# A change to a kernel

A Trainium2 kernel in raw Bass. Each change is traced through the code before it is run; then its result is given, and at the end why.

## The kernel

This version passes the check below. Parts that the changes do not touch are left out, as marked.

~~~python
from contextlib import ExitStack
import concourse.bass as bass
from concourse import mybir
P = 128
F32 = mybir.dt.float32
BF16 = mybir.dt.bfloat16
U32 = mybir.dt.uint32
I32 = mybir.dt.int32
ALU = mybir.AluOpType
ACT = mybir.ActivationFunctionType
X_AXIS = mybir.AxisListType.X
S = 512
TT = S // P
E = 128
H = 16
D = E // H
G = 4
HG = H // G
VW = 32
PARTS = 3
STACK = PARTS * PARTS * D
MAXROW = 96
SCALE = float(D) ** -0.5
# ... lines 24 to 28 left out
class LoopCounts:
    made = 0
    def __init__(self, eng, number):
        self.eng, self.number = eng, number
        LoopCounts.made += 1
        self.name = f"loop{LoopCounts.made}"
        self.due = eng.alloc_register(f"{self.name}_due")
        self.multiples = {}
    def multiple(self, scale):
        if scale not in self.multiples:
            self.multiples[scale] = self.eng.alloc_register(f"{self.name}_times{scale}")
            self.eng.reg_mul(self.multiples[scale], self.number, scale)
        return self.multiples[scale]
    def free(self):
        for register in (self.due, *self.multiples.values()):
            self.eng.free_register(register)
class Batch:
    def __init__(self, loop, scale=1, offset=0):
        self.loop, self.scale, self.offset = loop, scale, offset
    def __add__(self, n):
        return Batch(self.loop, self.scale, self.offset + n)
    def __sub__(self, n):
        return self + -n
    def __mul__(self, n):
        return Batch(self.loop, self.scale * n, self.offset * n)
    __radd__, __rmul__ = __add__, __mul__
def value(n):
    if not isinstance(n, Batch):
        return n
    scaled = n.loop.number if n.scale == 1 else n.loop.multiple(n.scale)
    if not n.offset:
        return scaled
    n.loop.eng.reg_add(n.loop.due, scaled, n.offset)
    return n.loop.due
def held(eng, n):
    if isinstance(n, Batch):
        eng.nop(nofuse=True)
def at(b):
    return b.loop.number + b.offset if isinstance(b, Batch) else b
def over_batches(eng, first, end, body):
    with eng.Fori(first, end - 1, 2) as number:
        loop = LoopCounts(eng, number)
        body(Batch(loop), first)
        body(Batch(loop, offset=1), first + 1)
        loop.free()
class Mem:
    def __init__(self, nc, ctx):
        self.nc, self.ctx = nc, ctx
    def sb(self, name, shape, dt=F32):
        return self.ctx.enter_context(self.nc.sbuf_tensor(name, shape, dt))
    def sem(self, name):
        return self.ctx.enter_context(self.nc.semaphore(name))
def load_constants(nc, m, dram, NB):
    ctx = ExitStack()
# ... lines 83 to 90 stand in the diff
            nc.gpsimd.memset(m["ident_bf"][:, :], 0.0).then_inc(set_, 1)
            nc.gpsimd.memset(m["mask_rows_q"][:, :], 0.0).then_inc(set_, 1)
            nc.gpsimd.memset(m["mask_rows_k"][:, :], 0.0).then_inc(set_, 1)
            nc.gpsimd.memset(m["minus_half"][:, :], -0.5).then_inc(set_, 1)
            nc.gpsimd.memset(m["euler"][:, :], 2.718281828459045).then_inc(set_, 1)
            nc.gpsimd.iota(m["iota8"][:, :], [[1, 8]], base=0, channel_multiplier=0).then_inc(set_, 1)
            pool.wait_ge(set_, 7)
            nc.gpsimd.tensor_copy(m["expert_ids"][:, :], m["iota8"][:, :]).then_inc(set_, 1)
            for name in ("ident", "ident_bf"):
                nc.gpsimd.affine_select(out=m[name][:, :], in_=m[name][:, :], compare_op=ALU.not_equal, fill=1.0,
                                        base=0, pattern=[[-1, P]], channel_multiplier=1).then_inc(set_, 1)
            nc.gpsimd.affine_select(out=m["mask_rows_q"][:, :], in_=m["mask_rows_q"][:, :], compare_op=ALU.is_ge,
                                    fill=MASKED, base=0, pattern=[[-1, P]], channel_multiplier=1).then_inc(set_, 1)
            nc.gpsimd.affine_select(out=m["mask_rows_k"][:, :], in_=m["mask_rows_k"][:, :], compare_op=ALU.is_ge,
                                    fill=MASKED, base=0, pattern=[[1, P]], channel_multiplier=-1).then_inc(set_, 1)
            for i in range(2):
                nc.gpsimd.memset(m["v_aug"][i][:, :, :, :], 0.0).then_inc(set_, 1)
# ... lines 108 to 123 stand in the diff
                sp.dma_start(m["x"][:, b, :].rearrange("p (t e) -> p t e", t=TT),
                             dram["x"][b].rearrange("(t p) e -> p t e", p=P)).then_inc(m["x_loaded"][min(b, 2)], 16)
            sp.dma_start(m["w1"][:, :, :], dram["w1"]).then_inc(m["experts_loaded"], 16)
            sp.dma_start(m["w2"][:, :, :], dram["w2"]).then_inc(m["experts_loaded"], 16)
        @block.scalar
        def _(act):
            n = 0
            for name in ("wqk0", "wv0", "wp0", "bqk0", "wqk1", "wv1", "w_gate_e", "b2", "b1"):
                nc.scalar.dma_start(m[name][:], dram[name]).then_inc(loaded, 16)
                n += 16
            for name in ("bv0", "bp0", "bg"):
                row = dram[name]
                nc.scalar.dma_start(m[name][:], bass.AP(row.tensor, row.offset, [[0, P], [1, row.shape[-1]]])
                                    ).then_inc(loaded, 16)
                n += 16
            act.wait_ge(loaded, n)
def attention(nc, m, psum, dram, NB, layer):
    causal = layer == 0
    wqk, wv = m[f"wqk{layer}"], m[f"wv{layer}"]
    x = m["x"]
# ... lines 144 to 147 left out
    with ExitStack() as ctx:
        mem = Mem(nc, ctx)
        L = f"l{layer}_"
        sb = lambda name, shape, dt=F32: mem.sb(L + name, shape, dt)
        sem = lambda name: mem.sem(L + name)
        q_stack, k_stack, v_aug = m["q_stack"], m["k_stack"], m["v_aug"]
        probs = sb("probs", [P, PSLOTS, S])
        stats = sb("stats", [P, TT, 6])
        mean_var = sb("mean_var", [P, TT, 2])
        rstd = sb("rstd", [P, 4, TT])
        xn = sb("xn", [P, TT, E])
        xnT = sb("xnT", [P, S])
        qk_f = [sb("q_f", [P, S]), sb("k_f", [P, S])]
        qk_parts = [sb("q_parts", [P, PARTS, S], BF16), sb("k_parts", [P, PARTS, S], BF16)]
        negmax = sb("negmax", [P, 2, HG * TT])
        negmax_parts = sb("negmax_parts", [P, PARTS, HG * TT], BF16)
        negmax_rest = sb("negmax_rest", [P, HG * TT])
        negmaxT = sb("negmaxT", [PARTS * HG * TT, P], BF16)
        oT = sb("oT", [P, S])
        recip = sb("recip", [P, TT * HG])
        attn = sb("attn", [P, 2, TT, E])
        if causal:
            attnT = sb("attnT", [P, S])
            projected = sb("projected", [P, TT, E])
        x_loaded = m["x_loaded"]
        stats_done = sem("stats_done")
        ln_step = sem("ln_step")
        xn_ready = sem("xn_ready")
# ... lines 176 to 201 left out
        block = ctx.enter_context(nc.Block())
# ... lines 203 to 206 left out
        keys = lambda t: (t + 1) * P if causal else S
# ... lines 208 to 225 left out
        def runs_of(i):
            return {"p": 0 <= i + 2 < NB, "s": 0 <= i + 1 < NB, "e": 0 <= i < NB, "f": 0 <= i - 1 < NB}
# ... lines 228 to 238 left out
        def bodies(eng, body):
            for n in (-2, -1, 0, 1):
                body(n, n)
            over_batches(eng, 2, NB - 2, body)
            for n in (NB - 2, NB - 1, NB):
                body(n, n)
        @block.sync
        def _(sp):
            def stack(b, n, g):
# ... lines 248 to 251 left out
                for which, tiles in enumerate((q_stack, k_stack)):
                    for i in range(PARTS):
                        rows = tiles[n % 2][i * PARTS * D:(i + 1) * PARTS * D, g * HG:(g + 1) * HG, :]
                        base = which * PARTS * P * S + g * HG * S
                        if which == 0:
                            src = bass.AP(scratch.tensor, base + i * P * S, [[0, PARTS], [H * S, D], [1, HG * S]])
                        else:
                            src = bass.AP(scratch.tensor, base, [[P * S, PARTS], [H * S, D], [1, HG * S]])
                        sp.dma_start(rows.rearrange("p h t -> p (h t)"), src).then_inc(stacked[g], 16)
            def max_out(b, n, g):
                sp.wait_ge(negmaxT_ready, value(b * G + g + 1))
                for i in range(PARTS):
                    dst = q_stack[n % 2][MAXROW + i:MAXROW + i + 1, g * HG:(g + 1) * HG, :]
                    sp.dma_start(dst.rearrange("p h (t q) -> p (h t) q", q=P),
                                 negmaxT[i * HG * TT:(i + 1) * HG * TT, :]).then_inc(max_rows, 16)
            def body(i, n):
                r = runs_of(n)
                if r["s"]:
                    stack(i + 1, n + 1, 3)
# ... lines 271 to 275 left out
                if r["p"]:
                    for which in range(2):
# ... lines 278 to 281 left out
                        dst = bass.AP(scratch.tensor, which * PARTS * P * S, [[S, P], [P * S, PARTS], [1, S]])
                        sp.dma_start(dst, qk_parts[which][:, :, :]).then_inc(parts_out, 16)
                    stack(i + 2, n + 2, 0)
                    stack(i + 2, n + 2, 1)
                if r["s"]:
                    max_out(i + 1, n + 1, 2)
                if r["p"]:
                    stack(i + 2, n + 2, 2)
            bodies(sp, body)
        @block.gpsimd
        def _(pool):
            def layernorm(b, n):
                pool.wait_ge(stats_done, value(2 * (b + 1)))
                held(pool, b)
                if n >= 1:
                    pool.wait_ge(xn_ready, value(b))
                    held(pool, b)
                rows_normalised(nc, m, pool, b, n < 1, ln_step, mean_var, rstd, xn, x, (xnT_mm, b)).then_inc(xn_ready, 1)
            def split(b, n, which):
                f, parts = qk_f[which], qk_parts[which]
                base = 8 * b + 4 * which
# ... lines 303 to 306 left out
                nc.gpsimd.tensor_scalar(parts[:, 0, :], f[:, :], 1.0, 0.0, ALU.mult, ALU.add).then_inc(split_step, 1)
                pool.wait_ge(split_step, value(base + 1))
                nc.gpsimd.tensor_tensor(f[:, :], f[:, :], parts[:, 0, :], ALU.subtract).then_inc(split_step, 1)
                pool.wait_ge(split_step, value(base + 2))
                held(pool, b)
                nc.gpsimd.tensor_scalar(parts[:, 1, :], f[:, :], 1.0, 0.0, ALU.mult, ALU.add).then_inc(split_step, 1)
                pool.wait_ge(split_step, value(base + 3))
                nc.gpsimd.tensor_tensor(parts[:, 2, :], f[:, :], parts[:, 1, :], ALU.subtract).then_inc(split_step, 1)
            def split_max(b, n, g):
                base = 4 * (b * G + g)
                src = negmax[:, g % 2, :]
                parts, rest = negmax_parts, negmax_rest
                pool.wait_ge(max_done, value(UNITS * b + TT * HG * (g + 1)))
                if n > 0 or g > 0:
                    pool.wait_ge(negmaxT_mm, value(b * G + g))
                    pool.wait_ge(negmax_step, value(base))
                held(pool, b)
                nc.gpsimd.tensor_copy(parts[:, 0, :], src).then_inc(negmax_step, 1)
                pool.wait_ge(negmax_step, value(base + 1))
                nc.gpsimd.tensor_tensor(rest[:, :], src, parts[:, 0, :], ALU.subtract).then_inc(negmax_step, 1)
                pool.wait_ge(negmax_step, value(base + 2))
                held(pool, b)
                nc.gpsimd.tensor_copy(parts[:, 1, :], rest[:, :]).then_inc(negmax_step, 1)
                pool.wait_ge(negmax_step, value(base + 3))
                nc.gpsimd.tensor_tensor(parts[:, 2, :], rest[:, :], parts[:, 1, :], ALU.subtract).then_inc(negmax_step, 1)
# ... lines 332 to 347 left out
        def _(pe):
            def scores_for_max(b, n, g, t, j):
# ... lines 350 to 357 left out
                last = nc.tensor.matmul(bank[:, 0:keys(t)], q_stack[n % 2][0:MAXROW, h, t * P:(t + 1) * P],
                                        k_stack[n % 2][0:MAXROW, h, 0:keys(t)], start=True, stop=not causal)
# ... lines 360 to 363 left out
            def scores_for_exp(b, n, g, t, j):
# ... lines 365 to 368 left out
                if t == 0 and j == 0:
                    pe.wait_ge(max_rows, value(16 * PARTS * (b * G + g + 1)))
                if n > 0 or taken > 0:
                    pe.wait_ge(exp_done, value(UNITS * b + taken))
                last = nc.tensor.matmul(bank[:, first(t):S], k_stack[n % 2][:, h, t * P:(t + 1) * P],
                                        q_stack[n % 2][:, h, first(t):S], start=True, stop=not causal)
# ... lines 375 to 390 left out
            def use_misc(use, n_use):
                kind, b, k = use
                if kind == "xnT":
                    pe.wait_ge(xn_ready, value(b + 1))
# ... lines 395 to 449 left out
        def _(act):
            def exp(b, n, quad, j):
# ... lines 452 to 456 left out
                nc.scalar.activation(probs[:, u % PSLOTS, c0:S], st_bank[bank_of(u)[0]][:, c0:S], ACT.Exp,
                                     scale=SCALE).then_inc(exp_done, 1)
            def read_misc(use, n_use):
# ... lines 460 to 466 left out
                if kind == "qk":
# ... lines 468 to 470 left out
                    bias = m["bqk0"][:, k:k + 1] if layer == 0 else 0.0
                    nc.scalar.activation(qk_f[k][:, :], misc[:, :], ACT.Identity, bias=bias).then_inc(qk_ready, 1)
                if kind == "max":
                    act.wait_ge(negmaxT_mm, value(b * G + k + 1))
                    if n_use > 0 or k > 0:
                        act.wait_ge(max_rows, value(16 * PARTS * (b * G + k)))
                    rows = PARTS * HG * TT
                    nc.scalar.copy(negmaxT[:, :], misc_bf[0:rows, 0:P]).then_inc(negmaxT_ready, 1)
# ... lines 479 to 505 left out
        def _(dve):
            def layernorm_stats(b, n):
                if layer == 0:
                    dve.wait_ge(x_loaded[min(n, 2)], 16 * (1 if n < 2 else NB - 2))
# ... lines 510 to 519 left out
            def read_misc(use, n_use):
                kind, b, k = use
                if kind == "v":
# ... lines 523 to 526 left out
                    src = misc[:, :].rearrange("p (t h d) -> p t h d", t=TT, h=H)
                    if layer == 0:
                        bias = m["bv0"][:, :].rearrange("p (h d) -> p h d", h=H)
# ... lines 530 to 532 left out
                    else:
                        nc.vector.tensor_copy(v, src).then_inc(v_ready, 1)
                if kind == "out":
# ... lines 536 to 541 left out
                    nc.vector.reciprocal(r, o[:, :, :, D]).then_inc(norm_step, 1)
# ... lines 543 to 546 left out
                    nc.vector.tensor_tensor(out, o[:, :, :, 0:D], r.unsqueeze(3).broadcast_to([P, TT, HG, D]),
                                            ALU.mult).then_inc(norm_step, 1)
                    if k == G - 1 and not causal:
                        dve.wait_ge(norm_step, value(done + 2))
                        nc.vector.tensor_tensor(x[:, at(b), :], x[:, at(b), :],
                                                attn[:, n_use % 2, :, :].rearrange("p t e -> p (t e)"),
                                                ALU.add).then_inc(x_done, 1)
                if kind == "proj":
# ... lines 555 to 557 left out
                    bias = m["bp0"][:, :].unsqueeze(1).broadcast_to([P, TT, E])
                    nc.vector.tensor_tensor(projected[:, :, :], misc[:, :].rearrange("p (t e) -> p t e", t=TT),
                                            bias, ALU.add).then_inc(biased, 1)
                    dve.wait_ge(biased, value(b + 1))
                    nc.vector.tensor_tensor(x[:, at(b), :], x[:, at(b), :], projected[:, :, :].rearrange("p t e -> p (t e)"),
                                            ALU.add).then_inc(x_done, 1)
# ... lines 564 to 576 left out
HID = 352
CHUNKS = [(c, min(P, HID - c)) for c in range(0, HID, P)]
BLOCK = 16
LN_STEPS = 8
def rows_normalised(nc, m, pool, b, first, step, var_mean, rstd, dst, x, free):
    base = LN_STEPS * b
    var, r, t, neg_mean = (rstd[:, k, :] for k in range(4))
    nc.gpsimd.tensor_scalar(var, var_mean[:, :, 1], EPS, 1.0, ALU.add, ALU.mult).then_inc(step, 1)
    nc.gpsimd.tensor_scalar(neg_mean, var_mean[:, :, 0], -1.0, 0.0, ALU.mult, ALU.add).then_inc(step, 1)
    pool.wait_ge(step, value(base + 2))
    nc.gpsimd.tensor_tensor(r, var, m["minus_half"][:, 0:TT], ALU.pow).then_inc(step, 1)
    pool.wait_ge(step, value(base + 3))
    nc.gpsimd.tensor_tensor(t, r, r, ALU.mult).then_inc(step, 1)
    pool.wait_ge(step, value(base + 4))
    nc.gpsimd.tensor_tensor(t, t, var, ALU.mult).then_inc(step, 1)
    pool.wait_ge(step, value(base + 5))
    held(pool, b)
    nc.gpsimd.tensor_scalar(t, t, -0.5, 1.5, ALU.mult, ALU.add).then_inc(step, 1)
    pool.wait_ge(step, value(base + 6))
    nc.gpsimd.tensor_tensor(r, r, t, ALU.mult).then_inc(step, 1)
    pool.wait_ge(step, value(base + 7))
    if not first:
        pool.wait_ge(free[0], value(free[1]))
    along_rows = lambda a: a.unsqueeze(2).broadcast_to([P, TT, E])
    nc.gpsimd.tensor_tensor(dst[:, :, :], x[:, at(b), :].rearrange("p (t e) -> p t e", t=TT), along_rows(neg_mean),
                            ALU.add).then_inc(step, 1)
    pool.wait_ge(step, value(base + 8))
    last = nc.gpsimd.tensor_tensor(dst[:, :, :], dst[:, :, :], along_rows(r), ALU.mult)
    return last
def row_statistics(nc, dve, b, first, stats, mean_var, x, stats_done, ln_step):
    if not first:
        dve.wait_ge(ln_step, value(LN_STEPS * b))
        dve.wait_ge(stats_done, value(2 * b))
    for t in range(TT):
        last = nc.vector.bn_stats(stats[:, t, :], x[:, at(b), t * E:(t + 1) * E])
    last.then_inc(stats_done, 1)
    dve.wait_ge(stats_done, value(2 * b + 1))
    held(dve, b)
    for t in range(TT):
        last = nc.vector.bn_aggr(mean_var[:, t, :], stats[:, t, :])
    last.then_inc(stats_done, 1)
def moe(nc, m, psum, dram, NB):
# ... lines 619 to 624 left out
    with ExitStack() as ctx:
        mem = Mem(nc, ctx)
        sb = lambda name, shape, dt=F32: mem.sb("moe_" + name, shape, dt)
        sem = lambda name: mem.sem("moe_" + name)
        w1, w2, w_loaded = m["w1"], m["w2"], m["experts_loaded"]
        stats, mean_var = sb("stats", [P, TT, 6]), sb("mean_var", [P, TT, 2])
        rstd, xn = sb("rstd", [P, 4, TT]), sb("xn", [P, TT, E])
        xnT = [sb(f"xnT{i}", [P, S]) for i in range(2)]
        hT = sb("hT", [P, NH, S])
        logits, top = sb("logits", [P, TT, NE]), sb("top", [P, TT, 8])
        top_at, chosen = sb("top_at", [P, TT, 8], U32), sb("chosen", [P, TT, 2])
# ... lines 636 to 639 left out
        weightsT = [sb(f"weightsT{i}", [NE, S]) for i in range(2)]
        stats_done, ln_step, xn_ready = sem("stats_done"), sem("ln_step"), sem("xn_ready")
# ... lines 642 to 649 left out
        GS, NY = 10, NE + 1
        block = ctx.enter_context(nc.Block())
        def bodies(eng, body):
            body(-1, -1)
            body(0, 0)
            over_batches(eng, 1, NB - 1, body)
            body(NB - 1, NB - 1)
        @block.gpsimd
        def _(pool):
            def body(i, n):
                if n + 1 < NB:
                    b, nb = i + 1, n + 1
                    pool.wait_ge(stats_done, value(2 * (b + 1)))
                    held(pool, b)
                    if nb >= 1:
                        pool.wait_ge(xn_ready, value(b))
                        held(pool, b)
                    rows_normalised(nc, m, pool, b, nb < 1, ln_step, mean_var, rstd, xn, x, (xnT_mm, b)
                                    ).then_inc(xn_ready, 1)
# ... lines 669 to 674 left out
        def _(pe):
# ... lines 676 to 703 left out
            def prepare(b, n, at):
                if at == AT_XT:
                    pe.wait_ge(xn_ready, value(b + 1))
                    if n >= 1:
                        pe.wait_ge(xnT_ready, value(b))
                    for t in range(TT):
                        last = nc.tensor.transpose(misc[:, t * P:(t + 1) * P], xn[:, t, :], ident[:, :])
# ... lines 711 to 724 left out
            def body(i, n):
                for u in range(NU + LAG):
# ... lines 727 to 730 left out
                    if n + 1 < NB:
# ... lines 732 to 736 left out
        def _(act):
            def body(i, n):
                for u in range(NU):
                    if n >= 0:
# ... lines 741 to 743 left out
                        nc.scalar.activation(hT[:, u % NH, :], h_bank[u % NH][:, :], ACT.Gelu,
                                             bias=m["b1"][:, u:u + 1]).then_inc(h_ready, 1)
                    if n + 1 < NB and u == AT_XT:
# ... lines 747 to 751 left out
                    if n + 1 < NB and u == AT_WT:
# ... lines 753 to 759 left out
        def _(dve):
            def choose(b, n):
                base = GS * b
                dve.wait_ge(gate_mm, value(b + 1))
                if n >= 1:
                    dve.wait_ge(gate_step, value(base))
                lg = small[:, 0:TT * NE].rearrange("p (t e) -> p t e", t=TT)
                nc.vector.tensor_tensor(logits[:, :, :], lg, m["bg"][:, :].unsqueeze(1).broadcast_to([P, TT, NE]),
                                        ALU.add).then_inc(gate_step, 1)
                dve.wait_ge(gate_step, value(base + 1))
# ... lines 770 to 773 left out
                dve.wait_ge(gate_step, value(base + 2))
# ... lines 775 to 778 left out
                dve.wait_ge(gate_step, value(base + 3))
                nc.vector.tensor_copy(chosen[:, :, :], top_at[:, :, 0:2]).then_inc(gate_step, 1)
                nc.vector.tensor_tensor(gap[:, :], top[:, :, 1], top[:, :, 0], ALU.subtract).then_inc(gate_step, 1)
                dve.wait_ge(ratio_ready, value(b + 1))
                nc.vector.tensor_scalar(total[:, :], ratio[:, :], 1.0, None, ALU.add).then_inc(gate_step, 1)
                dve.wait_ge(gate_step, value(base + 6))
                nc.vector.reciprocal(share[:, 0, :], total[:, :]).then_inc(gate_step, 1)
                dve.wait_ge(gate_step, value(base + 7))
                nc.vector.tensor_tensor(share[:, 1, :], ratio[:, :], share[:, 0, :], ALU.mult).then_inc(gate_step, 1)
                dve.wait_ge(gate_step, value(base + 8))
                for k in range(2):
                    for t in range(TT):
                        last = nc.vector.tensor_scalar(share_of[:, k, t, :], m["expert_ids"][:, :], chosen[:, t, k:k + 1],
                                                       share[:, k, t:t + 1], ALU.is_equal, ALU.mult)
                last.then_inc(gate_step, 1)
                dve.wait_ge(gate_step, value(base + 9))
# ... lines 795 to 797 left out
                nc.vector.tensor_tensor(weights[n % 2][:, :, :], share_of[:, 0, :, :], share_of[:, 1, :, :],
                                        ALU.add).then_inc(gate_step, 1)
            def add_expert(b, n, e):
                y = NY * b + e
                dve.wait_ge(chunk_used, value(NU * b + (e + 1) * FC))
                if n > 0 or e > 0:
                    dve.wait_ge(y_added, value(y))
                for t in range(TT):
                    xt = x[:, at(b), t * E:(t + 1) * E]
                    last = nc.vector.scalar_tensor_tensor(xt, y_bank[(n * NY + e) % 2][:, t * E:(t + 1) * E],
                                                          weights[n % 2][:, t, e:e + 1], xt, ALU.mult, ALU.add)
                last.then_inc(y_added, 1)
            def body(i, n):
                if n + 1 < NB:
                    row_statistics(nc, dve, i + 1, n + 1 < 1, stats, mean_var, x, stats_done, ln_step)
                for e in range(NE):
                    if n >= 0:
                        add_expert(i, n, e)
                    if e == AT_GATE // FC and n + 1 < NB:
                        choose(i + 1, n + 1)
                if n >= 0:
                    dve.wait_ge(y_mm, value(i + 1))
                    dve.wait_ge(y_added, value(NY * i + NE))
# ... lines 821 to 847 stand in the diff
        raw = mem.sb("fp4_raw", [P, 7, HID])
# ... lines 849 to 855 stand in the diff
                for k, name in enumerate(("w_gate", "w_up")) for i, (c, r) in enumerate(CHUNKS)]
        jobs.append((6, P, HID, dram["w_down"]))
        turns = [(k * len(CHUNKS) + i, 0, E, r, m["w_in_T"][:, k, c:c + r])
                 for k in range(2) for i, (c, r) in enumerate(CHUNKS)]
        turns += [(6, c, r, P, m["w_down_T"][0:r, i, :]) for i, (c, r) in enumerate(CHUNKS)]
        @block.sync
        def _(sp):
            for slot, rows, width, src in jobs:
                sp.dma_start(raw[0:rows, slot, 0:width], src).then_inc(loaded, 16)
            sp.wait_ge(loaded, 16 * len(jobs))
        @block.vector
        def _(dve):
# ... lines 868 to 879 stand in the diff
                nc.tensor.transpose(psum[k % 8][0:cols, 0:rows], quant[0:rows, slot, c:c + cols],
                                    m["ident"][0:rows, 0:rows]).then_inc(turned, 1)
        @block.scalar
        def _(act):
            for k, (_, _, cols, rows, dst) in enumerate(turns):
                act.wait_ge(turned, k + 1)
                nc.scalar.copy(dst, psum[k % 8][0:cols, 0:rows]).then_inc(taken, 1)
def fp4_ffn(nc, m, psum, dram, NB, out):
    x, ident = m["x"], m["ident"]
    gate_bank, up_bank, turn_bank, down_bank, misc = psum[0:2], psum[2:4], psum[4:6], psum[6], psum[7]
    NC = len(CHUNKS)
    with ExitStack() as ctx:
        mem = Mem(nc, ctx)
        sb = lambda name, shape, dt=F32: mem.sb("fp4_" + name, shape, dt)
        sem = lambda name: mem.sem("fp4_" + name)
        stats, mean_var = sb("stats", [P, TT, 6]), sb("mean_var", [P, TT, 2])
        rstd, xn, xq, xqT = sb("rstd", [P, 4, TT]), sb("xn", [P, TT, E]), sb("xq", [P, TT, E]), sb("xqT", [P, S])
        gated = sb("gated", [P, 2, HID])
# ... lines 898 to 913 stand in the diff
                body(n, n)
            over_batches(eng, 3, NB - 1, body)
            for n in (NB - 1, NB):
# ... lines 917 to 922 stand in the diff
                    held(pool, i)
                    if n >= 0:
# ... lines 925 to 931 stand in the diff
            def body(i, n):
                if 0 <= n < NB:
                    for t in range(TT):
                        u = TT * i + t
                        if t == 0:
                            pe.wait_ge(xqT_ready, value(i + 1))
                        if n > 0 or t >= 2:
                            pe.wait_ge(h_done, value(u - 1))
                        for k, bank in enumerate((gate_bank, up_bank)):
                            last = nc.tensor.matmul(bank[t % 2][:, 0:HID], xqT[:, t * P:(t + 1) * P],
                                                    m["w_in_T"][:, k, :], start=True, stop=True)
# ... lines 943 to 949 stand in the diff
                        for t in range(TT):
                            last = nc.tensor.transpose(turn_bank[(n * NC + k) % 2][0:r, t * P:(t + 1) * P],
                                                       hq[:, t * HID + c:t * HID + c + r], ident[:, :])
                        last.then_inc(turned, 1)
                    pe.wait_ge(taken, value(NC * (b + 1)))
                    if n - 1 > 0:
                        pe.wait_ge(added, value(b))
                    for t in range(TT):
                        for k, (c, r) in enumerate(CHUNKS):
                            last = nc.tensor.matmul(down_bank[:, t * P:(t + 1) * P], hqT[0:r, k, t * P:(t + 1) * P],
# ... lines 960 to 966 stand in the diff
                        last = nc.tensor.transpose(misc[:, t * P:(t + 1) * P], xq[:, t, :], ident[:, :])
                    last.then_inc(xqT_mm, 1)
# ... lines 969 to 974 stand in the diff
                        u = TT * i + t
                        act.wait_ge(in_mm, value(u + 1))
# ... lines 977 to 982 stand in the diff
                        act.wait_ge(turned, value(NC * b + k + 1))
                        if n - 1 > 0 and k == 0:
                            act.wait_ge(down_mm, value(b))
                        nc.scalar.copy(hqT[0:r, k, :], turn_bank[(n * NC + k) % 2][0:r, :]).then_inc(taken, 1)
                if n + 1 < NB:
                    act.wait_ge(xqT_mm, value(i + 2))
                    if n >= 0:
                        act.wait_ge(in_mm, value(TT * (i + 1)))
                    nc.scalar.copy(xqT[:, :], misc[:, :]).then_inc(xqT_ready, 1)
            bodies(act, body)
        @block.vector
# ... lines 994 to 1030 stand in the diff
            def body(i, n):
                if 0 <= n - 1:
                    b = i - 1
                    sp.wait_ge(added, value(b + 1))
                    sp.dma_start(out[at(b)].rearrange("(t p) e -> p t e", p=P),
                                 result[:, (n - 1) % 2, :].rearrange("p (t e) -> p t e", t=TT)).then_inc(stored[(n - 1) % 2], 16)
            bodies(sp, body)
            for s in stored:
                sp.wait_ge(s, 16 * NB // 2)
def build(nc, ins, out, NB, until=4):
    with ExitStack() as ctx:
        mem = Mem(nc, ctx)
        dram = dict(ins)
        dram["scratch"] = nc.dram_tensor("scratch", [2, PARTS, P, S], BF16, kind="Internal").ap()
        m = {
            "x": mem.sb("x_res", [P, NB, S]),
            "ident": mem.sb("ident", [P, P]), "ident_bf": mem.sb("ident_bf", [P, P], BF16),
            "mask_rows_q": mem.sb("mask_rows_q", [P, P], BF16), "mask_rows_k": mem.sb("mask_rows_k", [P, P], BF16),
            "minus_half": mem.sb("minus_half", [P, 8]), "euler": mem.sb("euler", [P, 8]),
            "iota8": mem.sb("iota8", [P, 8], I32), "expert_ids": mem.sb("expert_ids", [P, 8]),
            "wqk0": mem.sb("wqk0", [P, 2, E]), "wv0": mem.sb("wv0", [P, E]), "wp0": mem.sb("wp0", [P, E]),
            "bqk0": mem.sb("bqk0", [P, 2]), "bv0": mem.sb("bv0", [P, E]), "bp0": mem.sb("bp0", [P, E]),
            "wqk1": mem.sb("wqk1", [P, 2, E]), "wv1": mem.sb("wv1", [P, E]),
            "w_gate_e": mem.sb("w_gate_e", [P, 8]), "bg": mem.sb("bg", [P, 8]),
            "b1": mem.sb("b1", [P, 32]), "b2": mem.sb("b2", [8, E]),
            "w_in_T": mem.sb("w_in_T", [P, 2, HID]), "w_down_T": mem.sb("w_down_T", [P, len(CHUNKS), E]),
        }
        m["q_stack"] = [mem.sb(f"q_stack{i}", [P, H, S], BF16) for i in range(2)]
        m["k_stack"] = [mem.sb(f"k_stack{i}", [P, H, S], BF16) for i in range(2)]
        m["v_aug"] = [mem.sb(f"v_aug{i}", [P, TT, H, VW]) for i in range(2)]
        m["w1"], m["w2"] = mem.sb("w1", [P, NE, FC * P]), mem.sb("w2", [P, NE * FC, E])
        m["x_loaded"] = [mem.sem(f"x_loaded{i}") for i in range(3)]
        m["experts_loaded"] = mem.sem("experts_loaded")
        psum = [ctx.enter_context(nc.psum_tensor(f"bank{i}", [P, S], F32)) for i in range(8)]
        load_constants(nc, m, dram, NB)
        attention(nc, m, psum, dram, NB, 0)
        if until >= 2:
            moe(nc, m, psum, dram, NB)
        if until >= 3:
            attention(nc, m, psum, dram, NB, 1)
        if until >= 4:
            fp4_weights(nc, m, psum, dram)
            fp4_ffn(nc, m, psum, dram, NB, out)
        else:
            with ExitStack() as c2:
                stored = c2.enter_context(nc.semaphore("stored"))
                block = c2.enter_context(nc.Block())
                @block.sync
                def _(sp):
                    for b in range(NB):
                        sp.dma_start(out[at(b)].rearrange("(t p) e -> p t e", p=P),
                                     m["x"][:, b, :].rearrange("p (t e) -> p t e", t=TT)).then_inc(stored, 16)
                    sp.wait_ge(stored, 16 * NB)
UNTIL = 4
def laid_out(inputs):
# ... lines 1086 to 1091 left out
    out = {
        "x": a["L0_attn_hidden_states"],
        "wqk0": np.stack([heads_last(wq), heads_last(wk)], axis=1), "wv0": wv, "wp0": a["L0_attn_w_proj"].T,
        "bqk0": np.stack([heads_last(bq)[0], heads_last(bk)[0]], axis=1), "bv0": bv,
        "bp0": a["L0_attn_b_proj"].reshape(1, E),
        "wqk1": np.stack([heads_last(a["L1_attn_w_Q"]), heads_last(a["L1_attn_w_K"])], axis=1),
# ... lines 1098 to 1104 left out
def kernel(**inputs):
# ... lines 1106 to 1109 left out
    ins = {k: nc.dram_tensor(f"in_{k}", list(v.shape), mybir.dt.from_np(v.dtype), kind="ExternalInput").ap()
           for k, v in arrays.items()}
    out = nc.dram_tensor("out", list(arrays["x"].shape), F32, kind="ExternalOutput").ap()
    build(nc, ins, out, arrays["x"].shape[0], UNTIL)
    got = run_bass_kernel_spmd(nc, [{f"in_{k}": v for k, v in arrays.items()}], core_ids=[0])
    return got.results[0]["out"]
~~~

## The check

Each version is built for the chip and then run in the instruction-level simulator with its race detector on. The run must end, and the outputs must be finite and agree with the reference within bounds. A version can fail by a data race, a semaphore race, a deadlock, NaN or inf, wrong values, a read of memory that it has not written, or a refusal by the build. The simulator fills memory that was never written with NaN and refuses most reads of bytes that still belong to an earlier tile.

## Change 1, to the kernel above

~~~diff
--- before.py
+++ after.py
@@ -83,8 +83,11 @@
     with ctx:
         loaded = ctx.enter_context(nc.semaphore("weights_loaded"))
         set_ = ctx.enter_context(nc.semaphore("constants_set"))
-        cleared = ctx.enter_context(nc.semaphore("stacks_cleared"))
+        q_cleared = ctx.enter_context(nc.semaphore("q_stacks_cleared"))
+        k_cleared = ctx.enter_context(nc.semaphore("k_stacks_cleared"))
         block = ctx.enter_context(nc.Block())
+        def zero(eng, stack, cleared):
+            eng.memset(stack[P // 2:P, :, :].rearrange("p h t -> p (h t)").bitcast(U32), 0).then_inc(cleared, 1)
         @block.gpsimd
         def _(pool):
             nc.gpsimd.memset(m["ident"][:, :], 0.0).then_inc(set_, 1)
@@ -108,16 +111,17 @@
             pool.wait_ge(set_, 14)
             for i in range(2):
                 nc.gpsimd.memset(m["v_aug"][i][:, :, :, D:D + 1], 1.0).then_inc(set_, 1)
+            pool.wait_ge(set_, 16)
+            zero(nc.gpsimd, m["q_stack"][0], q_cleared)
+            pool.wait_ge(q_cleared, 1)
         @block.vector
         def _(dve):
-            half = P // 2
-            for name in ("q_stack", "k_stack"):
-                for i in range(2):
-                    nc.vector.memset(m[name][i][half:P, :, :].rearrange("p h t -> p (h t)").bitcast(U32), 0
-                                     ).then_inc(cleared, 1)
-            dve.wait_ge(cleared, 4)
             for i in range(2):
-                nc.vector.memset(m["k_stack"][i][MAXROW:MAXROW + PARTS, :, :], 1.0).then_inc(cleared, 1)
+                zero(nc.vector, m["k_stack"][i], k_cleared)
+            dve.wait_ge(k_cleared, 2)
+            for i in range(2):
+                nc.vector.memset(m["k_stack"][i][MAXROW:MAXROW + PARTS, :, :], 1.0).then_inc(k_cleared, 1)
+            zero(nc.vector, m["q_stack"][1], q_cleared)
         @block.sync
         def _(sp):
             for b in range(NB):
@@ -821,27 +825,43 @@
                     nc.vector.tensor_tensor(x[:, at(i), :], x[:, at(i), :], y_bank[(n * NY + NE) % 2][:, :],
                                             ALU.add).then_inc(y_added, 1)
             bodies(dve, body)
-QUANT_STEPS = 10
+QUANT_STEPS = 9
 ROUND = 1.5 * 2.0 ** 22
-def quantise(nc, dve, step, base, src, dst, tmp, rows, nblocks):
-    n = nblocks * BLOCK
-    blocks = lambda a: a.rearrange("p (b k) -> p b k", k=BLOCK)
-    amax, scale, inv, shrunk = (tmp["scales"][0:rows, k, 0:nblocks] for k in range(4))
-    q, c = tmp["quotient"][0:rows, 0:n], tmp["rounder"][0:rows, 0:n]
-    over = lambda s: s.unsqueeze(2).broadcast_to([rows, nblocks, BLOCK])
-    def step_done(ins, k):
-        ins.then_inc(step, 1)
-        dve.wait_ge(step, value(base + k))
-    step_done(nc.vector.tensor_reduce(amax, blocks(src), X_AXIS, ALU.max, apply_absolute_value=True), 1)
-    step_done(nc.vector.tensor_scalar(scale, amax, 1.0 / 6.0, 1e-12, ALU.mult, ALU.max), 2)
-    step_done(nc.vector.reciprocal(inv, scale), 3)
-    step_done(nc.vector.tensor_scalar(shrunk, inv, 1.0 - 2.0 ** -23, None, ALU.mult), 4)
-    step_done(nc.vector.tensor_tensor(blocks(q), blocks(src), over(shrunk), ALU.mult), 5)
-    step_done(nc.vector.tensor_scalar(c.bitcast(I32), q.bitcast(I32), 0x7F800000, None, ALU.bitwise_and), 6)
-    step_done(nc.vector.tensor_scalar(c, c, 1.0, ROUND, ALU.max, ALU.mult), 7)
-    step_done(nc.vector.tensor_tensor(q, q, c, ALU.add), 8)
-    step_done(nc.vector.tensor_tensor(q, q, c, ALU.subtract), 9)
-    nc.vector.tensor_tensor(blocks(dst), blocks(q), over(scale), ALU.mult).then_inc(step, 1)
+class Quantiser:
+    def __init__(self, nc, tmp, step, rows, nblocks):
+        self.nc, self.step, self.rows, self.nblocks = nc, step, rows, nblocks
+        self.amax, self.scale, self.inv, self.shrunk = (tmp["scales"][0:rows, k, 0:nblocks] for k in range(4))
+        self.q, self.c = (tmp[name][0:rows, 0:nblocks * BLOCK] for name in ("quotient", "rounder"))
+        self.tmp = tmp
+    def blocks(self, a):
+        return a.rearrange("p (b k) -> p b k", k=BLOCK)
+    def over(self, per_block):
+        return per_block.unsqueeze(2).broadcast_to([self.rows, self.nblocks, BLOCK])
+    def quotient(self, dve, base, src):
+        vec = self.nc.vector
+        vec.tensor_reduce(self.amax, self.blocks(src), X_AXIS, ALU.max, apply_absolute_value=True).then_inc(self.step, 1)
+        dve.wait_ge(self.step, value(base + 1))
+        vec.tensor_scalar(self.scale, self.amax, 1.0 / 6.0, 1e-12, ALU.mult, ALU.max).then_inc(self.step, 1)
+        dve.wait_ge(self.step, value(base + 2))
+        vec.reciprocal(self.inv, self.scale).then_inc(self.step, 1)
+        dve.wait_ge(self.step, value(base + 3))
+        vec.tensor_scalar(self.shrunk, self.inv, 1.0 - 2.0 ** -23, None, ALU.mult).then_inc(self.step, 1)
+        dve.wait_ge(self.step, value(base + 4))
+        vec.tensor_tensor(self.blocks(self.q), self.blocks(src), self.over(self.shrunk), ALU.mult).then_inc(self.step, 1)
+        dve.wait_ge(self.step, value(base + 5))
+        vec.tensor_scalar(self.c.bitcast(I32), self.q.bitcast(I32), 0x7F800000, None, ALU.bitwise_and
+                          ).then_inc(self.step, 1)
+    def rounder(self, dve, base):
+        dve.wait_ge(self.step, value(base + 6))
+        self.nc.vector.tensor_scalar(self.c, self.c, 1.0, ROUND, ALU.max, ALU.mult).then_inc(self.step, 1)
+    def rounded(self, dve, base):
+        dve.wait_ge(self.step, value(base + 7))
+        self.nc.vector.tensor_tensor(self.q, self.q, self.c, ALU.add).then_inc(self.step, 1)
+        dve.wait_ge(self.step, value(base + 8))
+        self.nc.vector.tensor_tensor(self.q, self.q, self.c, ALU.subtract).then_inc(self.step, 1)
+    def scaled(self, eng, base, dst):
+        eng.wait_ge(self.step, value(base + 9))
+        return eng.tensor_tensor(self.blocks(dst), self.blocks(self.q), self.over(self.scale), ALU.mult)
 def fp4_weights(nc, m, psum, dram):
     with ExitStack() as ctx:
         mem = Mem(nc, ctx)
@@ -849,7 +869,7 @@
         quant = mem.sb("fp4_quant", [P, 7, HID])
         tmp = {"scales": mem.sb("fp4w_scales", [P, 4, HID // BLOCK]), "quotient": mem.sb("fp4w_quotient", [P, HID]),
                "rounder": mem.sb("fp4w_rounder", [P, HID])}
-        loaded, step = mem.sem("fp4w_loaded"), mem.sem("fp4w_step")
+        loaded, step, made = mem.sem("fp4w_loaded"), mem.sem("fp4w_step"), mem.sem("fp4w_made")
         turned, taken = mem.sem("fp4w_turned"), mem.sem("fp4w_taken")
         block = ctx.enter_context(nc.Block())
         jobs = [(k * len(CHUNKS) + i, r, E, dram[name][c:c + r, :])
@@ -868,12 +888,15 @@
             dve.wait_ge(loaded, 16 * len(jobs))
             for k, (slot, rows, width, _) in enumerate(jobs):
                 if k:
-                    dve.wait_ge(step, QUANT_STEPS * k)
-                quantise(nc, dve, step, QUANT_STEPS * k, raw[0:rows, slot, 0:width], quant[0:rows, slot, 0:width],
-                         tmp, rows, width // BLOCK)
+                    dve.wait_ge(made, k)
+                w = Quantiser(nc, tmp, step, rows, width // BLOCK)
+                w.quotient(dve, QUANT_STEPS * k, raw[0:rows, slot, 0:width])
+                w.rounder(dve, QUANT_STEPS * k)
+                w.rounded(dve, QUANT_STEPS * k)
+                w.scaled(dve, QUANT_STEPS * k, quant[0:rows, slot, 0:width]).then_inc(made, 1)
         @block.tensor
         def _(pe):
-            pe.wait_ge(step, QUANT_STEPS * len(jobs))
+            pe.wait_ge(made, len(jobs))
             for k, (slot, c, cols, rows, _) in enumerate(turns):
                 if k >= 8:
                     pe.wait_ge(taken, k - 7)
@@ -898,16 +921,22 @@
         h, hq = sb("h", [P, TT * HID]), sb("hq", [P, TT * HID])
         hqT = sb("hqT", [P, NC, S])
         result = sb("result", [P, 2, S])
-        tmp = {"scales": sb("scales", [P, 4, TT * HID // BLOCK]), "quotient": sb("quotient", [P, TT * HID]),
-               "rounder": sb("rounder", [P, TT * HID])}
+        work = lambda name, n: {"scales": sb(name + "_scales", [P, 4, n // BLOCK]),
+                                "quotient": sb(name + "_quotient", [P, n]), "rounder": sb(name + "_rounder", [P, n])}
+        minus_round = sb("minus_round", [P, 1])
         stats_done, ln_step, xn_ready = sem("stats_done"), sem("ln_step"), sem("xn_ready")
+        x_step, h_step = sem("x_step"), sem("h_step")
         x_quant, h_quant = sem("x_quant"), sem("h_quant")
+        less_one = sem("less_one")
+        round_set = sem("round_set")
         xqT_mm, xqT_ready = sem("xqT_mm"), sem("xqT_ready")
         in_mm = sem("in_mm")
         silu_done = sem("silu_done")
         h_done = sem("h_done")
         turned, taken = sem("turned"), sem("taken")
         down_mm, added, stored = sem("down_mm"), sem("added"), [sem("stored0"), sem("stored1")]
+        xw = Quantiser(nc, work("x", S), x_step, P, S // BLOCK)
+        hw = Quantiser(nc, work("h", TT * HID), h_step, P, TT * HID // BLOCK)
         block = ctx.enter_context(nc.Block())
         def bodies(eng, body):
             for n in (-1, 0, 1, 2):
@@ -917,6 +946,7 @@
                 body(n, n)
         @block.gpsimd
         def _(pool):
+            nc.gpsimd.memset(minus_round[:, :], -ROUND).then_inc(round_set, 1)
             def body(i, n):
                 if n + 1 < NB:
                     pool.wait_ge(stats_done, value(2 * (i + 2)))
@@ -925,7 +955,14 @@
                         pool.wait_ge(xn_ready, value(i + 1))
                         held(pool, i)
                     rows_normalised(nc, m, pool, i + 1, n < 0, ln_step, mean_var, rstd, xn, x,
-                                    (x_quant, QUANT_STEPS * (i + 1))).then_inc(xn_ready, 1)
+                                    (x_step, QUANT_STEPS * (i + 1))).then_inc(xn_ready, 1)
+                    if n >= 0:
+                        pool.wait_ge(xqT_mm, value(i + 1))
+                    xw.scaled(pool, QUANT_STEPS * (i + 1), xq[:, :, :].rearrange("p t e -> p (t e)")).then_inc(x_quant, 1)
+                if 0 <= n < NB:
+                    if n > 0:
+                        pool.wait_ge(turned, value(NC * i))
+                    hw.scaled(pool, QUANT_STEPS * i, hq[:, :]).then_inc(h_quant, 1)
             bodies(pool, body)
         @block.tensor
         def _(pe):
@@ -943,7 +980,7 @@
                         last.then_inc(in_mm, 1)
                 if 0 <= n - 1:
                     b = i - 1
-                    pe.wait_ge(h_quant, value(QUANT_STEPS * (b + 1)))
+                    pe.wait_ge(h_quant, value(b + 1))
                     for k, (c, r) in enumerate(CHUNKS):
                         if n - 1 > 0 or k >= 2:
                             pe.wait_ge(taken, value(NC * b + k - 1))
@@ -960,7 +997,7 @@
                                                     m["w_down_T"][0:r, k, :], start=k == 0, stop=k == NC - 1)
                     last.then_inc(down_mm, 1)
                 if n + 1 < NB:
-                    pe.wait_ge(x_quant, value(QUANT_STEPS * (i + 2)))
+                    pe.wait_ge(x_quant, value(i + 2))
                     if n >= 0:
                         pe.wait_ge(xqT_ready, value(i + 1))
                     for t in range(TT):
@@ -969,6 +1006,7 @@
             bodies(pe, body)
         @block.scalar
         def _(act):
+            act.wait_ge(round_set, 1)
             def body(i, n):
                 if 0 <= n < NB:
                     for t in range(TT):
@@ -977,6 +1015,10 @@
                         if n > 0 or t >= 2:
                             act.wait_ge(h_done, value(u - 1))
                         nc.scalar.activation(gated[:, t % 2, :], gate_bank[t % 2][:, 0:HID], ACT.Silu).then_inc(silu_done, 1)
+                    act.wait_ge(h_step, value(QUANT_STEPS * i + 6))
+                    nc.scalar.activation(hw.c, hw.c, ACT.Relu, bias=minus_round[:, :], scale=ROUND).then_inc(less_one, 1)
+                    act.wait_ge(less_one, value(i + 1))
+                    nc.scalar.activation(hw.c, hw.c, ACT.Copy, bias=ROUND).then_inc(h_step, 1)
                 if 0 <= n - 1:
                     b = i - 1
                     for k, (c, r) in enumerate(CHUNKS):
@@ -994,37 +1036,34 @@
         def _(dve):
             def body(i, n):
                 if n + 1 < NB:
-                    b = i + 1
-                    row_statistics(nc, dve, b, n < 0, stats, mean_var, x, stats_done, ln_step)
+                    row_statistics(nc, dve, i + 1, n < 0, stats, mean_var, x, stats_done, ln_step)
                 if 0 <= n < NB:
                     for t in range(TT):
-                        u = TT * i + t
-                        dve.wait_ge(silu_done, value(u + 1))
+                        dve.wait_ge(silu_done, value(TT * i + t + 1))
                         if t == 0 and n > 0:
-                            dve.wait_ge(h_quant, value(QUANT_STEPS * i))
+                            dve.wait_ge(h_step, value(QUANT_STEPS * i))
                         nc.vector.tensor_tensor(h[:, t * HID:(t + 1) * HID], gated[:, t % 2, :], up_bank[t % 2][:, 0:HID],
                                                 ALU.mult).then_inc(h_done, 1)
                     dve.wait_ge(h_done, value(TT * (i + 1)))
                     if n > 0:
-                        dve.wait_ge(turned, value(NC * i))
-                        dve.wait_ge(x_quant, value(QUANT_STEPS * (i + 1)))
-                    elif n == 0:
-                        dve.wait_ge(x_quant, QUANT_STEPS)
-                    quantise(nc, dve, h_quant, QUANT_STEPS * i, h[:, :], hq[:, :], tmp, P, TT * HID // BLOCK)
-                if n + 1 < NB:
-                    b = i + 1
-                    dve.wait_ge(xn_ready, value(b + 1))
-                    if n >= 0:
-                        dve.wait_ge(h_quant, value(QUANT_STEPS * b))
-                        dve.wait_ge(xqT_mm, value(b))
-                    quantise(nc, dve, x_quant, QUANT_STEPS * b, xn[:, :, :].rearrange("p t e -> p (t e)"),
-                             xq[:, :, :].rearrange("p t e -> p (t e)"), tmp, P, S // BLOCK)
+                        dve.wait_ge(h_quant, value(i))
+                    hw.quotient(dve, QUANT_STEPS * i, h[:, :])
                 if 0 <= n - 1:
                     b = i - 1
                     dve.wait_ge(down_mm, value(b + 1))
                     if n - 1 >= 2:
                         dve.wait_ge(stored[(n - 1) % 2], value(8 * (b - (n - 1) % 2)))
                     nc.vector.tensor_tensor(result[:, (n - 1) % 2, :], x[:, at(b), :], down_bank[:, :], ALU.add).then_inc(added, 1)
+                if n + 1 < NB:
+                    b = i + 1
+                    dve.wait_ge(xn_ready, value(b + 1))
+                    if n >= 0:
+                        dve.wait_ge(x_quant, value(b))
+                    xw.quotient(dve, QUANT_STEPS * b, xn[:, :, :].rearrange("p t e -> p (t e)"))
+                    xw.rounder(dve, QUANT_STEPS * b)
+                    xw.rounded(dve, QUANT_STEPS * b)
+                if 0 <= n < NB:
+                    hw.rounded(dve, QUANT_STEPS * i)
             bodies(dve, body)
         @block.sync
         def _(sp):
~~~

### Trace

1. Hunks in order.
- load_constants head: semaphore `cleared` becomes `q_cleared` and `k_cleared`; helper `zero` clears partitions 64 to 127 of a stack as U32.
- load_constants Pool and DVE: Pool clears `q_stack[0]`; DVE clears both `k_stack`s and `q_stack[1]`, and writes the ones rows.
- `quantise` becomes class `Quantiser`; QUANT_STEPS goes from 10 to 9; the tenth operation is `scaled`, with its own semaphore.
- fp4_weights: new semaphore `made`; PE waits on it.
- fp4_ffn head: separate work buffers for x and h, `minus_round`, `x_step`, `h_step`, `less_one`, `round_set`.
- fp4_ffn Pool: memset of `minus_round`; `xw.scaled` into `xq`, `hw.scaled` into `hq`.
- fp4_ffn PE: waits on `x_quant` and `h_quant` in units of one.
- fp4_ffn ACT: Relu and Copy on `hw.c`.
- fp4_ffn DVE: reordered body.

2. Stack clearing, memory. `stack[P // 2:P, :, :]` starts at partition 64, and its row is 16*512 bf16, so 4096 U32 words. Each of the four stacks is cleared once: `q_stack[0]` by Pool, the other three by DVE. The ones go to `k_stack` rows 96 to 98, after `dve.wait_ge(k_cleared, 2)`. Only the two `k_stack` clears raise `k_cleared` before that wait; the two ones memsets come later on the same engine and raise it to 4. No bytes are shared between Pool and DVE here, and a memset into SBUF is legal on both. The memory side closes.

3. Stack clearing, semaphore. Which increments can meet `pool.wait_ge(q_cleared, 1)`? `zero(nc.gpsimd, m["q_stack"][0], q_cleared)` adds 1 from Pool. `zero(nc.vector, m["q_stack"][1], q_cleared)` adds 1 from DVE, on the same semaphore.
The DVE instruction comes after `dve.wait_ge(k_cleared, 2)` and the two ones memsets. None of them depends on Pool: `k_cleared` is raised by DVE alone. Pool's side comes after `pool.wait_ge(set_, 16)`, and the printed increments of `set_` are Pool's own.
So no printed wait orders DVE's increment against Pool's wait, in either direction. If DVE is first, the value is 1 while Pool's clear is still running, and the wait passes on the wrong increment. If Pool is first, DVE's increment still arrives unordered with the wait. The Trainium skill's overview states that engines run in parallel and synchronise only through semaphores. A threshold of 1 out of a total of 2, with two unordered producers, identifies neither.

4. Could timing or the end of the block excuse it? DVE does about 2*4096 words and 2*8192 bf16 elements before its clear, and Pool does smaller memsets and selects, so Pool probably increments first. That is a duration, not an order. An end-of-block barrier would come after both the wait and the increment, so it cannot order them with each other. The values in memory need not go wrong, because Pool issues nothing printed after the wait, but the wait itself stays ambiguous on every schedule.

5. fp4_weights, in comparison. For job 0 the `step` values run 1 to 6 in `quotient`, 7 in `rounder`, 8 and 9 in `rounded`; `scaled` waits for base+9 and raises `made`. Job 1 has base 9 and first waits `made` >= 1, so `amax`, `scale` and `q` are free. For the last job, base is 54 and its last step brings `step` to 63. `jobs` holds 7 entries, so PE's `made` >= 7 covers all of `quant`. All increments are DVE's. QUANT_STEPS = 9 agrees with nine step increments.

6. `h_step`, two engines on one semaphore: is it the same fault? For i=0, DVE raises it to 6. ACT waits for `QUANT_STEPS * i + 6`, runs Relu, waits `less_one` >= 1, and raises 7 with Copy. DVE's `rounded` waits for 7 before raising 8 and then 9. Next batch: DVE waits `h_step` >= 9 and `h_quant` >= 1, then raises 10 to 15; ACT waits 15 and raises 16. DVE cannot add between 6 and 7, so each threshold has one possible producer. This handover is ordered.

7. ACT arithmetic. `c` holds 2^e, the exponent part of the quotient. Relu gives max(2^e*R - R, 0), and Copy adds R. For 2^e = 1/2 or 0 the result is R; for 1, R; for 2, 2R; for 4, 4R. The old code gave max(2^e, 1)*R, the same. The bias pointer `minus_round` is [128,1], written by Pool before `round_set`, and ACT waits `round_set` >= 1 before its body. The bias value is written under that name before its first read.

8. x path, n=-1 (i+1=0): DVE statistics, Pool normalises `xn`, DVE waits `xn_ready` >= 1 and raises `x_step` to 9, Pool waits for 9 and writes `xq`, raising `x_quant` to 1. At n=0 Pool waits `x_step` >= 9 before overwriting `xn`, whose readers are DVE steps 1 and 5. It waits `xqT_mm` >= 1 before overwriting `xq`. DVE waits `x_quant` >= 1 before overwriting `xw.amax`, `scale` and `q`. At a middle n=5, Pool's `xqT_mm` threshold is 6, and PE waits `x_quant` >= 7 after the new scaling. At n=NB-1 the branch is skipped everywhere. No overlap remains.

9. h path. `hq` is overwritten by Pool after `turned` >= NC*i, which is 3 at n=1 and 15 at n=5; PE reads it after `h_quant` >= b+1. `hw.scale` and `hw.q` are read by Pool until `h_quant` = i, which DVE awaits before `quotient`. `h` is rewritten after `h_step` >= 9*i. Separate x and h work buffers remove the old sharing, so the dropped cross-waits protected bytes that are no longer common.

10. Deadlock check at body n=1. PE needs `h_quant` >= 1, from Pool's body 0, after DVE's `rounded` at the end of body 0. ACT first waits `h_step` >= 15 from DVE's `quotient`, then serves `turned`. DVE's `down_mm` wait comes after that `quotient`, so PE's transposes and ACT's copies can proceed. Pool's normalisation needs only statistics issued at the head of DVE's body, and DVE's x part waits on it later. At n=NB only the PE, ACT, DVE and store branch for b=NB-1 remains. No cycle appears.

11. Operands and space. Pool's `tensor_tensor` reads `q` and `scale` and writes `xq` or `hq`, all SBUF, so the Trainium skill's PSUM rule for GpSimd is kept. The new ffn buffers add about 4.6 KiB per partition (2048 + 2048 + 512 + a small tile); the full sum is not formable, since NB and several shapes are left out.

12. Weighing. The quantiser rework holds on every printed line; its riskiest access, Pool reading `hw.q` after ACT and DVE, is closed by the wait on base+9. The fault is in the constants block, met before anything else: `pool.wait_ge(q_cleared, 1)` can be met by either Pool's or DVE's unordered increment. The forecast is a report of a semaphore race at `q_cleared`; the remaining doubt is whether the detector reports a wait that nothing printed relies on.

Verdict before the run: it fails with a semaphore race (chance of passing: 13 in 100).

### Result

The version failed with a semaphore race.

~~~text
SemaphoreRace: Pool (I-124) waits for semaphore $106 q_stacks_cleared >= 1, which can be met by Pool (I-79) (incremented it to 1) and also by DVE (I-88) (incremented it to 2): on hardware the wait may pass after either.
~~~

## Trying a fix

Step 3 of the trace found this fault. The message's Pool (I-79) is the clear of `q_stack[0]`, raising `q_cleared` to 1; DVE (I-88) is the clear of `q_stack[1]`, raising it to 2. Pool's wait I-124 needs a count that Pool alone raises.

~~~diff
--- before.py
+++ after.py
@@ -122,5 +122,5 @@
             for i in range(2):
                 nc.vector.memset(m["k_stack"][i][MAXROW:MAXROW + PARTS, :, :], 1.0).then_inc(k_cleared, 1)
-            zero(nc.vector, m["q_stack"][1], q_cleared)
+            zero(nc.vector, m["q_stack"][1], k_cleared)
         @block.sync
         def _(sp):
~~~

`q_cleared` now has one increment, Pool's own, before Pool's wait. DVE's `k_cleared` reaches 5, but its last three increments are issued after `dve.wait_ge(k_cleared, 2)`, so none can meet that wait. All four stacks are still cleared, with no added buffer or semaphore. The remaining risk is a second fault in the quantiser handovers that the first report hid; the printed counts there close. Chance of passing: 89 in 100.

The patched version passed the check.

The pass confirms that DVE's increment of `q_cleared` was the whole reported fault, and that no second one lay behind it under this check; it was not run on a chip. The patch cures it: Pool's wait now has one producer. It adds no wait and keeps the split of the clears. It gives up only the naming, since `k_cleared` now also counts a `q_stack` clear; a third semaphore for that clear would keep the names apart.

## Why change 1 failed

The rule is the message's own: a wait must not be meetable by different increments that nothing orders. An increment that the wait does not count is safe when it is ordered after the wait, or after the increments that it does count; DVE's was neither.

In the passing kernel only DVE raised `cleared`, and `dve.wait_ge(cleared, 4)` needed all four clears, with the ones memsets issued after it.

On a chip (not run) the wait cannot hang, and no printed Pool instruction in that block follows it, so by the code only the checker objects.

The trace in hindsight. Step 3 decided it. The message settles the doubt in step 12 about whether the detector reports a wait that nothing relies on.
Step 10 is false in "Pool's normalisation needs only statistics": it also waits for `xn_ready`, its own `ln_step` steps and, at n=1, `x_step` >= 18, which DVE's body 0 supplies; the no-cycle finding stands.
Step 11 is false in "about 4.6 KiB": 2048 + 2048 + 512 + 4 is 4612 bytes, or 4.5 KiB.
Step 4's "Pool probably increments first" was a guess that agrees with the run. The trace named no second fault, and the patched version showed none.

To carry over. When a change splits work between two engines but lets both raise one semaphore by 1 each, check every wait below the total: unless each increment that the wait does not count is ordered after the wait, or after the increments that it counts, the wait identifies no producer, even if nothing after it needs the data.
